# Start-up reordered: the LoRA B factor goes through the common load, transpose and split pipeline, features run first in each chunk, and weight prefetch is shortened

A Trainium2 kernel in raw Bass, reviewed for correctness before it was run.

## The reference

~~~python
import numpy as np
import jax
import jax.numpy as jnp
def _softmax(x, axis=-1):
    return jax.nn.softmax(x, axis=axis)
def _gelu(x):
    return jax.nn.gelu(x, approximate=True)
def _silu(x):
    return jax.nn.silu(x)
def _sigmoid(x):
    return jax.nn.sigmoid(x)
def _layernorm(x, axis=-1, eps=1e-05):
    m = jnp.mean(x, axis=axis, keepdims=True)
    v = jnp.var(x, axis=axis, keepdims=True)
    return (x - m) / jnp.sqrt(v + eps)
def _scatter_add(tgt, idx, src, axis=0):
    return tgt.at[idx].add(src)
def _segment_sum(src, seg, n):
    return jax.ops.segment_sum(src, seg, n)
kernel_name = 'mk_cond_resid_d2_seqx_r4_52c477'
def setup_inputs(seed: int=0):
    np.random.seed(seed)
    _w = jnp.asarray
    def _rec_inputs():
        import jax
        import jax.numpy as jnp
        _rk = jax.random.key(seed)
        x = -0.000125 + 0.9999 * jax.random.normal(jax.random.fold_in(_rk, 1), (8, 256, 1024), jnp.float32)
        _lenS = 256 - jax.random.randint(jax.random.fold_in(_rk, 7), (8,), 0, max(1, 256 // 4) + 1, jnp.int32)
        _lenS2 = 256 - jax.random.randint(jax.random.fold_in(_rk, 8), (8,), 0, max(1, 256 // 4) + 1, jnp.int32)
        itok_B_0_7 = jax.random.randint(jax.random.fold_in(_rk, 11), (8,), 0, 8, jnp.int32)
        itok_B_0_15 = jax.random.randint(jax.random.fold_in(_rk, 12), (8,), 0, 16, jnp.int32)
        return (x, itok_B_0_7, itok_B_0_15)
    x, itok_B_0_7, itok_B_0_15 = _rec_inputs()
    def _L0_cond_setup():
        import jax, jax.numpy as jnp
        import numpy as np
        TOP_K = 2
        LANG_BIAS = 5.0
        SCALING = 32.0 / 16.0
        LANGUAGE_PAD_ID = -1
        key = jax.random.key(seed)
        ks = jax.random.split(key, 6)
        B, T, D, O, E, R = (4, 512, 1024, 1024, 8, 16)
        x = jax.random.normal(ks[0], (B, T, D), dtype=jnp.float32)
        language_ids = jax.random.randint(ks[1], (B,), 0, E).astype(jnp.int64)
        W = jax.random.normal(ks[2], (O, D), dtype=jnp.float32) * (1.0 / np.sqrt(D))
        Wr = jax.random.normal(ks[3], (E, D), dtype=jnp.float32) * (1.0 / np.sqrt(D))
        A = jax.random.normal(ks[4], (E, R, D), dtype=jnp.float32) * (1.0 / np.sqrt(D))
        Bm = jax.random.normal(ks[5], (O, R), dtype=jnp.float32) * 0.0
        Bm = jnp.broadcast_to(Bm, (E, O, R)) + jax.random.normal(ks[5], (E, O, R), dtype=jnp.float32) * 0.02
        return {'x': x, 'language_ids': language_ids, 'W': W, 'Wr': Wr, 'A': A, 'B': Bm}
    _L0_cond_all = _L0_cond_setup()
    _L0_cond_in = {k: v for k, v in _L0_cond_all.items() if k in ('W', 'Wr', 'A', 'B')}
    del _L0_cond_all
    def _L1_cond_setup():
        import jax, jax.numpy as jnp
        import numpy as np
        MAX_LORAS = 16
        IN, OUT = (1024, 1024)
        B, S = (8, 512)
        key = jax.random.key(seed)
        k1, k2, k3 = jax.random.split(key, 3)
        x = jax.random.normal(k1, (B, S, IN), dtype=jnp.float32)
        adapter_ids = jax.random.randint(k2, (B,), 0, MAX_LORAS)
        weight = jax.random.normal(k3, (MAX_LORAS, OUT, IN), dtype=jnp.float32) * 0.02
        return {'x': x, 'adapter_ids': adapter_ids, 'weight': weight}
    _L1_cond_all = _L1_cond_setup()
    _L1_cond_in = {k: v for k, v in _L1_cond_all.items() if k in ('weight',)}
    del _L1_cond_all
    return {'x': x, 'itok_B_0_7': itok_B_0_7, 'itok_B_0_15': itok_B_0_15, 'L0_cond_W': _L0_cond_in['W'], 'L0_cond_Wr': _L0_cond_in['Wr'], 'L0_cond_A': _L0_cond_in['A'], 'L0_cond_B': _L0_cond_in['B'], 'L1_cond_weight': _L1_cond_in['weight']}
def reference(x, itok_B_0_7, itok_B_0_15, L0_cond_W, L0_cond_Wr, L0_cond_A, L0_cond_B, L1_cond_weight):
    import jax
    import jax.numpy as jnp
    def _L0_cond_ref(x, language_ids, W, Wr, A, B):
        import jax, jax.numpy as jnp
        import numpy as np
        TOP_K = 2
        LANG_BIAS = 5.0
        SCALING = 32.0 / 16.0
        LANGUAGE_PAD_ID = -1
        base = jnp.einsum('btd,od->bto', x, W)
        E = Wr.shape[0]
        logits = jnp.einsum('btd,ed->bte', x.astype(jnp.float32), Wr.astype(jnp.float32))
        expert_targets = language_ids
        valid = expert_targets >= 0
        tgt = jnp.where(valid, expert_targets, 0)
        bias = jax.nn.one_hot(tgt, E, dtype=logits.dtype) * LANG_BIAS
        bias = jnp.where(valid[:, None], bias, 0.0)
        logits = logits + bias[:, None, :]
        topw, topi = jax.lax.top_k(logits, TOP_K)
        weights = jax.nn.softmax(topw, axis=-1)
        gates = jnp.sum(jax.nn.one_hot(topi, E, dtype=weights.dtype) * weights[..., None], axis=-2)
        gates = gates.astype(x.dtype)
        h = jnp.einsum('btd,erd->bter', x, A)
        lora_out = jnp.einsum('bter,bte,eor->bto', h, gates, B)
        return base + SCALING * lora_out
    def _L1_cond_ref(x, adapter_ids, weight):
        import jax, jax.numpy as jnp
        import numpy as np
        MAX_LORAS = 16
        IN, OUT = (1024, 1024)
        B, S = (8, 512)
        w = weight[adapter_ids]
        return jnp.einsum('bsi,boi->bso', x, w)
    x = x + _L0_cond_ref(x, itok_B_0_7, L0_cond_W, L0_cond_Wr, L0_cond_A, L0_cond_B)
    x = x + _L1_cond_ref(x, itok_B_0_15, L1_cond_weight)
    return x
_drawn_inputs = setup_inputs
def setup_inputs(seed=0):
    import zlib
    import numpy as np
    out = dict(_drawn_inputs(seed))
    spreads = {}
    factors = {'L0_cond_Wr': 4.977}
    for name, (base, spread) in spreads.items():
        noise = np.random.default_rng([zlib.crc32(name.encode()), seed]).standard_normal(out[name].shape)
        drawn = base * np.exp(spread * noise) if base else spread * noise
        out[name] = jnp.asarray(drawn.astype(out[name].dtype))
    for name, factor in factors.items():
        out[name] = (out[name] * factor).astype(out[name].dtype)
    return out
~~~

## The kernel before

This version passed the check below.

~~~python
import concourse.bass as bass
from concourse import mybir
from contextlib import ExitStack
def cond_resid_kernel(nc, x, lang_ids, adapter_ids, w0, wr, a, b, w1, out):
    F32 = mybir.dt.float32
    F32R = mybir.dt.float32r
    I32 = mybir.dt.int32
    U32 = mybir.dt.uint32
    ALU = mybir.AluOpType
    ACT = mybir.ActivationFunctionType
    NB, T, D = x.shape
    E, R, _ = a.shape
    NA = w1.shape[0]
    P = 128
    Q = 4
    S = P // Q
    DQ = D // Q
    M = D // P
    CH = 512
    NCH = NB * T // CH
    BPC = CH // T
    XT = CH // P
    TT = T // P
    HALF = 512
    KH = HALF // P
    NH = BPC * M // KH
    ER = E * R
    FC = ER + E
    LANG_BIAS = 5.0
    SCALING = 2.0
    WPC = M + BPC * M
    GROUPS = 3
    RING = GROUPS * KH
    RAW = 4
    BANKS = 7
    OUTS = 4
    L1_OUTS = NH * TT
    assert WPC % RING == 0 and ER == P and L1_OUTS % OUTS == 0 and M == 8 and L1_OUTS == 8
    AHEAD = 7
    FIRST = [("x", 0), ("x", 1), ("x", 2), ("x", 3), ("w", 0), ("w", 1), ("a", 0)] + \
        [("w", n) for n in range(2, AHEAD)]
    BEFORE_GATES = [("w", n) for n in range(AHEAD, 14)]
    AFTER_GATES = [("w", 14), ("w", 15)]
    AFTER_L0 = [[], [], [], [], [("w", 16)], [("w", 17)], [("w", 18)], [("w", 19)]]
    def after_l1(j, last):
        if j == 1:
            return [("w", n) for n in range(20, WPC)]
        if last:
            return []
        return {0: [("x", t) for t in range(XT)], 2: [("w", n) for n in range(WPC, WPC + 4)],
                3: [("w", n) for n in range(WPC + 4, WPC + AHEAD)]}[j]
    def body_order(last):
        return (BEFORE_GATES + AFTER_GATES + [t for l in AFTER_L0 for t in l] +
                [t for j in range(NH) for t in after_l1(j, last)])
    N_FIRST = len(FIRST)
    N_BODY = len(body_order(False))
    assert N_FIRST % RAW == 0 and N_BODY % RAW == 0 and N_BODY == WPC + XT
    POS = {False: {t: i for i, t in enumerate(body_order(False))},
           True: {t: i for i, t in enumerate(body_order(True))}}
    FIRST_POS = {t: i for i, t in enumerate(FIRST)}
    x_rows = x.rearrange("n t d -> (n t) d")
    out_rows = out.rearrange("n t d -> (n t) d")
    a_rows = a.rearrange("e r d -> (e r) d")
    w1_rows = w1.rearrange("n o i -> (n o) i")
    b_view = b.rearrange("e (p o) r -> p e (o r)", p=P)
    ctx = ExitStack()
    with ctx:
        def sb(name, shape, dt=F32):
            return ctx.enter_context(nc.sbuf_tensor(name, shape, dt))
        def pb(name, shape):
            return ctx.enter_context(nc.psum_tensor(name, shape, F32))
        def sem(name):
            return ctx.enter_context(nc.semaphore(name))
        xT_hi, xT_lo = sb("xT_hi", [P, M, CH], F32R), sb("xT_lo", [P, M, CH], F32R)
        x1T_hi, x1T_lo = sb("x1T_hi", [P, M, CH], F32R), sb("x1T_lo", [P, M, CH], F32R)
        w_hi, w_lo = sb("w_hi", [P, GROUPS, M, HALF], F32R), sb("w_lo", [P, GROUPS, M, HALF], F32R)
        fac = sb("fac", [P, M, 2, FC], F32R)
        bT_hi, bT_lo = sb("bT_hi", [ER, D], F32R), sb("bT_lo", [ER, D], F32R)
        gT_hi, gT_lo = sb("gT_hi", [ER, CH], F32R), sb("gT_lo", [ER, CH], F32R)
        raw = sb("raw", [P, RAW, D])
        turned = sb("turned", [P, 2, M, P])
        out_stage = sb("out_stage", [P, OUTS, HALF])
        b_raw = out_stage[:, 0:2, :].rearrange("p s (e f) -> p (s e) f", f=M * R)
        b_sorted = out_stage[:, 2:4, :].rearrange("p s (o f) -> p (s o) f", f=ER)
        wr_turned = sb("wr_turned", [P, M, S])
        ident = sb("ident", [P, P])
        iota_i = sb("iota_i", [P, E], I32)
        iota_f = sb("iota_f", [P, E])
        lang_i = sb("lang_i", [P, NB], I32)
        lang_f = sb("lang_f", [P, NB])
        bias = sb("bias", [P, NB, E])
        adapters = sb("adapters", [1, NB], I32)
        logits = sb("logits", [P, XT, E])
        top = sb("top", [P, XT, 8])
        top_i = sb("top_i", [P, XT, 8], U32)
        pick = sb("pick", [P, XT, 2])
        largest = sb("largest", [P, XT])
        drop = sb("drop", [P, XT])
        second = sb("second", [P, XT])
        total = sb("total", [P, XT])
        share = sb("share", [P, XT])
        gate1 = sb("gate1", [P, XT])
        gate2 = sb("gate2", [P, XT])
        hot1 = sb("hot1", [P, XT, E])
        hot2 = sb("hot2", [P, XT, E])
        gates = sb("gates", [P, XT, E])
        h = sb("h", [P, XT, FC])
        gated = sb("gated", [P, XT, ER])
        wr_raw = gated[:, 0:2, :].rearrange("p j f -> p (j f)")
        banks = pb("banks", [P, BANKS, HALF])
        gT_ps = pb("gT_ps", [ER, CH])
        h_ps = banks[:, 0:XT, 0:2 * FC].rearrange("p j (s f) -> p j s f", s=2)
        bT_ps = banks[:, 0:2, :].rearrange("p k f -> p (k f)")
        def l0_bank(k):
            return (XT + k) % BANKS
        def l1_bank(n):
            return (XT + M + n) % BANKS
        raw_loaded = [sem(f"raw_loaded{s}") for s in range(RAW)]
        small_loaded = sem("small_loaded")
        b_loaded = sem("b_loaded")
        b_sorted_done = sem("b_sorted_done")
        adapters_loaded = sem("adapters_loaded")
        wr_zeroed = sem("wr_zeroed")
        consts = sem("consts")
        ones_added = sem("ones_added")
        transposed = sem("transposed")
        wr_transposed = sem("wr_transposed")
        hi_done = sem("hi_done")
        x_done = sem("x_done")
        w_done = sem("w_done")
        fac_hi_done = sem("fac_hi_done")
        fac_done = sem("fac_done")
        bT_turned = sem("bT_turned")
        bT_hi_done = sem("bT_hi_done")
        bT_done = sem("bT_done")
        w0_used = sem("w0_used")
        h_ready = sem("h_ready")
        h_lo_copied = sem("h_lo_copied")
        gate_steps = sem("gate_steps")
        drop_ready = sem("drop_ready")
        second_ready = sem("second_ready")
        gated_ready = sem("gated_ready")
        gT_turned = sem("gT_turned")
        gT_hi_done = sem("gT_hi_done")
        gT_done = sem("gT_done")
        l0_ready = sem("l0_ready")
        x1_hi_done = sem("x1_hi_done")
        x1_done = sem("x1_done")
        l1_ready = sem("l1_ready")
        l1_copied = sem("l1_copied")
        stored = [sem(f"stored{s}") for s in range(OUTS)]
        setup = sem("setup")
        GATE_STEPS = 10
        def place(item, ch, last):
            return FIRST_POS[item] if ch is None else ch * N_BODY + (N_FIRST + POS[last][item])
        def slot(item, ch, last, n):
            return (FIRST_POS[item] if ch is None else POS[last][item]) % n
        def fills(item, ch, last):
            if ch is None:
                return FIRST_POS[item] // RAW + 1
            return ch * (N_BODY // RAW) + (N_FIRST // RAW + POS[last][item] // RAW + 1)
        def base(ch):
            return 0 if ch is None else ch
        def ring(t, n):
            s = n % RING
            return t[:, s // KH, :, (s % KH) * P:(s % KH + 1) * P]
        def dest(hi, item):
            kind, n = item
            if kind == "x":
                return (xT_hi if hi else xT_lo)[:, :, n * P:(n + 1) * P]
            if kind == "a":
                return fac[:, :, 0 if hi else 1, 0:ER]
            return ring(w_hi if hi else w_lo, n)
        def bT_slices(q):
            src = bT_ps.rearrange("p (o q m s) -> p q m s o", o=M, q=Q, m=M)[:, q]
            return src, lambda t: t[:].rearrange("p (m q s o) -> p q m s o", m=M, q=Q, o=M)[:, q]
        block = ctx.enter_context(nc.Block())
        @block.sync
        def _(sp):
            def rows(item, ch, ids):
                kind, n = item
                if kind == "a":
                    return a_rows[:, :].rearrange("(q s) d -> s q d", s=S)
                if kind == "x":
                    t0 = n * P if ch is None else ch * CH + (CH + n * P)
                    return x_rows[bass.ds(t0, P), :].rearrange("(q s) d -> s q d", s=S)
                if n < M or n >= WPC:
                    return w0.rearrange("(q m s) d -> m s q d", m=M, s=S)[n % WPC]
                row, m = (n - M) // M, (n - M) % M
                return w1_rows[bass.ds(ids[row] * D, D), :].rearrange("(q m s) d -> m s q d", m=M, s=S)[m]
            def load(item, ch, last, ids=None):
                s = slot(item, ch, last, RAW)
                n = place(item, ch, last)
                if ch is not None or n >= RAW:
                    sp.wait_ge(transposed, n - (RAW - 1))
                src = rows(item, ch, ids)
                for c in range(Q):
                    sp.dma_start(raw[c * S:(c + 1) * S, s, :].rearrange("p (q j) -> p q j", q=Q),
                                 src[:, :, c * DQ:(c + 1) * DQ]).then_inc(raw_loaded[s], 16)
            for item in FIRST:
                load(item, None, False)
            sp.wait_ge(adapters_loaded, 16)
            def body(ch, last):
                ids = [sp.value_load(adapters[0:1, bass.ds(ch * BPC + r, 1)], min_val=0, max_val=NA - 1)
                       for r in range(BPC)]
                for item in body_order(last):
                    load(item, ch, last, ids)
            with sp.Fori(0, NCH - 1) as ch:
                body(ch, False)
            body(NCH - 1, True)
        @block.gpsimd
        def _(pool):
            nc.gpsimd.memset(wr_raw, 0.0).then_inc(wr_zeroed, 1)
            nc.gpsimd.memset(ident[:], 0.0).then_inc(consts, 1)
            nc.gpsimd.iota(iota_i[:], [[1, E]], base=0, channel_multiplier=0).then_inc(consts, 1)
            pool.wait_ge(consts, 1)
            nc.gpsimd.affine_select(out=ident[:], in_=ident[:], compare_op=ALU.not_equal, fill=1.0, base=0,
                                    pattern=[[-1, P]], channel_multiplier=1).then_inc(consts, 1)
            pool.wait_ge(consts, 3)
            pool.wait_ge(b_loaded, 16)
            nc.gpsimd.tensor_copy(b_sorted.rearrange("p o (e r) -> p e o r", e=E),
                                  b_raw.rearrange("p e (o r) -> p e o r", r=R)).then_inc(b_sorted_done, 1)
            def add_ones(item, ch, last):
                kind, n = item
                if kind != "w":
                    return
                m = n % WPC % M
                s = slot(item, ch, last, RAW)
                spot = raw[:, s, :].rearrange("p (q j) -> p q j", q=Q)[:, :, m * S:(m + 1) * S]
                pool.wait_ge(raw_loaded[s], fills(item, ch, last) * (Q * 16))
                nc.gpsimd.tensor_tensor(spot, spot, ident[:].rearrange("p (q j) -> p q j", q=Q), ALU.add)\
                    .then_inc(ones_added, 1)
            for item in FIRST:
                add_ones(item, None, False)
            def body(ch, last):
                for item in body_order(last):
                    add_ones(item, ch, last)
            with pool.Fori(0, NCH - 1) as ch:
                body(ch, False)
            body(NCH - 1, True)
        @block.vector
        def _(dve):
            def two_before(item, ch, last):
                order, at = (FIRST, FIRST_POS[item]) if ch is None else (body_order(last), POS[last][item])
                return order[at - 2] if at >= 2 else None if ch is None else ("w", AHEAD - 2 + at)
            def made(item, ch):
                if item is None:
                    return
                kind, n = item
                if kind == "w":
                    dve.wait_ge(w_done, base(ch) * WPC + (n + 1))
                elif kind == "x":
                    dve.wait_ge(x_done, n + 1 if ch is None else ch * XT + (XT + n + 1))
                else:
                    dve.wait_ge(fac_done, 1)
            def turn(item, ch, last):
                kind, n = item
                s = slot(item, ch, last, RAW)
                if kind == "w":
                    dve.wait_ge(ones_added, base(ch) * WPC + (n + 1))
                else:
                    dve.wait_ge(raw_loaded[s], fills(item, ch, last) * (Q * 16))
                made(two_before(item, ch, last), ch)
                nc.vector.transpose(turned[:, slot(item, ch, last, 2)].rearrange("p m (q s) -> p q m s", q=Q),
                                    raw[:, s, :].rearrange("p (q m j) -> p q m j", q=Q, m=M))\
                    .then_inc(transposed, 1)
            def low(item, ch, last):
                kind, n = item
                dve.wait_ge(hi_done, place(item, ch, last) + 1)
                nc.vector.tensor_tensor(dest(False, item), turned[:, slot(item, ch, last, 2)],
                                        dest(True, item).bitcast(F32), ALU.subtract)\
                    .then_inc({"x": x_done, "w": w_done, "a": fac_done}[kind], 1)
            def make(items, ch, last):
                for before, item in zip([None] + items, items + [None]):
                    if item:
                        turn(item, ch, last)
                    if before:
                        low(before, ch, last)
            make(FIRST[0:7], None, False)
            dve.wait_ge(small_loaded, (Q + 1) * 16)
            nc.vector.transpose(wr_turned[:], wr_raw.rearrange("p (m j) -> p m j", m=M)).then_inc(wr_transposed, 1)
            dve.wait_ge(fac_hi_done, 1)
            nc.vector.tensor_tensor(fac[:, :, 1, ER:FC], wr_turned[:, :, 0:E], fac[:, :, 0, ER:FC].bitcast(F32),
                                    ALU.subtract).then_inc(fac_done, 1)
            dve.wait_ge(consts, 3)
            nc.vector.tensor_copy(iota_f[:], iota_i[:]).then_inc(setup, 1)
            nc.vector.tensor_copy(lang_f[:], lang_i[:]).then_inc(setup, 1)
            dve.wait_ge(setup, 2)
            nc.vector.tensor_tensor(bias[:], iota_f[:].unsqueeze(1).to_broadcast([P, NB, E]),
                                    lang_f[:].unsqueeze(2).to_broadcast([P, NB, E]), ALU.is_equal).then_inc(setup, 1)
            dve.wait_ge(setup, 3)
            nc.vector.tensor_scalar(bias[:], bias[:], LANG_BIAS, None, ALU.mult).then_inc(setup, 1)
            dve.wait_ge(setup, 4)
            dve.wait_ge(bT_hi_done, Q)
            for q in range(Q):
                src, dst = bT_slices(q)
                nc.vector.tensor_tensor(dst(bT_lo), src, dst(bT_hi).bitcast(F32), ALU.subtract).then_inc(bT_done, 1)
            make(FIRST[7:], None, False)
            def make_gates(ch):
                at = lambda k: ch * GATE_STEPS + k
                dve.wait_ge(h_lo_copied, ch + 1)
                nc.vector.tensor_tensor(h[:], h_ps[:, :, 0, :], h[:], ALU.add).then_inc(gate_steps, 1)
                dve.wait_ge(gate_steps, at(1))
                nc.vector.tensor_tensor(
                    logits[:].rearrange("p (r t) e -> p r t e", r=BPC),
                    h[:, :, ER:FC].rearrange("p (r t) e -> p r t e", r=BPC),
                    bias[:, bass.ds(ch * BPC, BPC), :].unsqueeze(2).to_broadcast([P, BPC, TT, E]),
                    ALU.add).then_inc(gate_steps, 1)
                dve.wait_ge(gate_steps, at(2))
                nc.vector.tensor_reduce(largest[:], logits[:], mybir.AxisListType.X, ALU.max)
                for j in range(XT):
                    last_max = nc.vector.max(top[:, j, :], logits[:, j, :])
                last_max.then_inc(gate_steps, 1)
                dve.wait_ge(gate_steps, at(3))
                nc.vector.tensor_tensor(drop[:], top[:, :, 1], largest[:], ALU.subtract).then_inc(drop_ready, 1)
                for j in range(XT):
                    last_index = nc.vector.max_index(top_i[:, j, :], top[:, j, :], logits[:, j, :])
                last_index.then_inc(gate_steps, 1)
                dve.wait_ge(gate_steps, at(4))
                nc.vector.tensor_copy(pick[:], top_i[:, :, 0:2]).then_inc(gate_steps, 1)
                dve.wait_ge(second_ready, ch + 1)
                nc.vector.tensor_scalar(total[:], second[:], 1.0, None, ALU.add).then_inc(gate_steps, 1)
                dve.wait_ge(gate_steps, at(6))
                for hot, k in ((hot1, 0), (hot2, 1)):
                    nc.vector.tensor_tensor(hot[:], iota_f[:].unsqueeze(1).to_broadcast([P, XT, E]),
                                            pick[:, :, k:k + 1].to_broadcast([P, XT, E]), ALU.is_equal)
                nc.vector.reciprocal(share[:], total[:]).then_inc(gate_steps, 1)
                dve.wait_ge(gate_steps, at(7))
                nc.vector.tensor_scalar(gate1[:], share[:], SCALING, None, ALU.mult)
                nc.vector.scalar_tensor_tensor(out=gate2[:], in0=second[:], scalar=SCALING, in1=share[:],
                                               op0=ALU.mult, op1=ALU.mult).then_inc(gate_steps, 1)
                dve.wait_ge(gate_steps, at(8))
                for hot, gate in ((hot1, gate1), (hot2, gate2)):
                    last_hot = nc.vector.tensor_tensor(hot[:], hot[:], gate[:].unsqueeze(2).to_broadcast([P, XT, E]),
                                                       ALU.mult)
                last_hot.then_inc(gate_steps, 1)
                dve.wait_ge(gate_steps, at(9))
                nc.vector.tensor_tensor(gates[:], hot1[:], hot2[:], ALU.add).then_inc(gate_steps, 1)
                dve.wait_ge(gate_steps, at(10))
                nc.vector.tensor_tensor(gated[:].rearrange("p j (e r) -> p j e r", e=E),
                                        h[:, :, 0:ER].rearrange("p j (e r) -> p j e r", e=E),
                                        gates[:].unsqueeze(3).to_broadcast([P, XT, E, R]),
                                        ALU.mult).then_inc(gated_ready, 1)
            def x1_low(k, ch):
                dve.wait_ge(x1_hi_done, ch * M + (k + 1))
                nc.vector.tensor_tensor(x1T_lo[:, k, :], banks[:, l0_bank(k), :], x1T_hi[:, k, :].bitcast(F32),
                                        ALU.subtract).then_inc(x1_done, 1)
            def body(ch, last):
                make(BEFORE_GATES, ch, last)
                make_gates(ch)
                dve.wait_ge(gT_hi_done, ch + 1)
                nc.vector.tensor_tensor(gT_lo[:], gT_ps[:], gT_hi[:].bitcast(F32), ALU.subtract).then_inc(gT_done, 1)
                make(AFTER_GATES, ch, last)
                for k in range(M):
                    x1_low(k, ch)
                    make(AFTER_L0[k], ch, last)
                for j in range(NH):
                    make(after_l1(j, last), ch, last)
            with dve.Fori(0, NCH - 1) as ch:
                body(ch, False)
            body(NCH - 1, True)
        @block.scalar
        def _(act):
            nc.scalar.sem_inc(l1_copied, L1_OUTS)
            for s in range(OUTS):
                nc.scalar.sem_inc(stored[s], 16)
            def high(item, ch, last):
                kind, n = item
                act.wait_ge(transposed, place(item, ch, last) + 1)
                if kind == "w" and ch is not None:
                    old = n - RING
                    if 0 <= old < M:
                        act.wait_ge(w0_used, ch * M + (old + 1))
                    else:
                        old_half = (old % WPC - M) // KH
                        since = 0 if old < 0 else L1_OUTS
                        act.wait_ge(l1_ready, ch * L1_OUTS + (since + (old_half + 1) * TT))
                elif kind == "x" and ch is not None:
                    act.wait_ge(w0_used, ch * M + M)
                nc.scalar.activation(dest(True, item), turned[:, slot(item, ch, last, 2)], ACT.Copy)\
                    .then_inc(hi_done, 1)
            high(FIRST[0], None, False)
            act.wait_ge(wr_zeroed, 1)
            for c in range(Q):
                act.dma_start(wr_raw[c * S:c * S + E, :], wr[:, c * DQ:(c + 1) * DQ]).then_inc(small_loaded, 16)
            act.dma_start(lang_i[:], lang_ids.partition_broadcast(P)).then_inc(small_loaded, 16)
            act.dma_start(adapters[:], adapter_ids.unsqueeze(0)).then_inc(adapters_loaded, 16)
            act.dma_start(b_raw, b_view).then_inc(b_loaded, 16)
            for item in FIRST[1:7]:
                high(item, None, False)
            act.wait_ge(wr_transposed, 1)
            nc.scalar.activation(fac[:, :, 0, ER:FC], wr_turned[:, :, 0:E], ACT.Copy).then_inc(fac_hi_done, 1)
            act.wait_ge(bT_turned, 1)
            for q in range(Q):
                src, dst = bT_slices(q)
                nc.scalar.activation(dst(bT_hi), src, ACT.Copy).then_inc(bT_hi_done, 1)
            for item in FIRST[7:]:
                high(item, None, False)
            def x1_high(k, ch):
                act.wait_ge(l0_ready, ch * M + (k + 1))
                nc.scalar.activation(x1T_hi[:, k, :], banks[:, l0_bank(k), :], ACT.Copy).then_inc(x1_hi_done, 1)
            def put_out(j, t, ch):
                n = j * TT + t
                row, half = j // (NH // BPC), j % (NH // BPC)
                s = n % OUTS
                fill = ch * (L1_OUTS // OUTS) + n // OUTS
                act.wait_ge(l1_ready, ch * L1_OUTS + (L1_OUTS + n + 1))
                act.wait_ge(stored[s], fill * 16 + 16)
                nc.scalar.activation(out_stage[:, s, :].rearrange("p (q k s) -> p q k s", q=Q, k=KH),
                                     banks[:, l1_bank(n), :].rearrange("p (k q s) -> p q k s", q=Q, k=KH),
                                     ACT.Copy).then_inc(l1_copied, 1)
                act.wait_ge(l1_copied, ch * L1_OUTS + (L1_OUTS + n + 1))
                dst = out_rows[bass.ds(ch * CH + (row * T + t * P), P), :]\
                    .rearrange("p (q h f) -> h p q f", q=Q, h=D // HALF)[half]
                act.dma_start(dst, out_stage[:, s, :].rearrange("p (q f) -> p q f", q=Q)).then_inc(stored[s], 16)
            def body(ch, last):
                for item in BEFORE_GATES:
                    high(item, ch, last)
                act.wait_ge(h_ready, ch + 1)
                nc.scalar.activation(h[:], h_ps[:, :, 1, :], ACT.Copy).then_inc(h_lo_copied, 1)
                act.wait_ge(drop_ready, ch + 1)
                nc.scalar.activation(second[:], drop[:], ACT.Exp).then_inc(second_ready, 1)
                act.wait_ge(gT_turned, ch + 1)
                nc.scalar.activation(gT_hi[:], gT_ps[:], ACT.Copy).then_inc(gT_hi_done, 1)
                for item in AFTER_GATES:
                    high(item, ch, last)
                for k in range(M):
                    x1_high(k, ch)
                    for item in AFTER_L0[k]:
                        high(item, ch, last)
                for j in range(NH):
                    items = after_l1(j, last)
                    for t in range(TT):
                        for item in items[t * len(items) // TT:(t + 1) * len(items) // TT]:
                            high(item, ch, last)
                        put_out(j, t, ch)
            with act.Fori(0, NCH - 1) as ch:
                body(ch, False)
            body(NCH - 1, True)
            for s in range(OUTS):
                act.wait_ge(stored[s], NCH * (L1_OUTS // OUTS) * 16 + 16)
        @block.tensor
        def _(pe):
            nc.tensor.sem_inc(l1_ready, L1_OUTS)
            pe.wait_ge(consts, 3)
            pe.wait_ge(b_sorted_done, 1)
            for o in range(M):
                turn_b = nc.tensor.transpose(bT_ps[:, o * P:(o + 1) * P], b_sorted[:, o, :], ident[:])
            turn_b.then_inc(bT_turned, 1)
            def products(ps, st_hi, st_lo, mv_hi, mv_lo, start, stop):
                nc.tensor.matmul(ps, st_hi, mv_hi, start=start, stop=False)
                nc.tensor.matmul(ps, st_hi, mv_lo, start=False, stop=False)
                return nc.tensor.matmul(ps, st_lo, mv_hi, start=False, stop=stop)
            def features(ch):
                pe.wait_ge(fac_done, 2)
                pe.wait_ge(bT_done, Q)
                for j in range(XT):
                    n = (j - XT - M) % BANKS
                    pe.wait_ge(l1_copied, ch * L1_OUTS + (n + 1))
                    t = slice(j * P, (j + 1) * P)
                    for m in range(M):
                        nc.tensor.matmul(banks[:, j, 0:2 * FC], xT_hi[:, m, t],
                                         fac[:, m, :, :].rearrange("p s f -> p (s f)"), start=m == 0, stop=False)
                        mm = nc.tensor.matmul(banks[:, j, 0:FC], xT_lo[:, m, t], fac[:, m, 0, :],
                                              start=False, stop=m == M - 1)
                mm.then_inc(h_ready, 1)
            def base_tile(k, ch):
                pe.wait_ge(w_done, ch * WPC + (k + 1))
                old = k + XT - BANKS
                if old < 0:
                    n = max(n for n in range(L1_OUTS) if l1_bank(n) == l0_bank(k))
                    pe.wait_ge(l1_copied, ch * L1_OUTS + (n + 1))
                elif old < XT:
                    pe.wait_ge(gate_steps, ch * GATE_STEPS + 1)
                else:
                    pe.wait_ge(x1_done, ch * M + (old - XT + 1))
                hi, lo = ring(w_hi, k), ring(w_lo, k)
                for m in range(M):
                    mm = products(banks[:, l0_bank(k), :], hi[:, m, :], lo[:, m, :], xT_hi[:, m, :], xT_lo[:, m, :],
                                  m == 0, False)
                mm.then_inc(w0_used, 1)
            def lora_tile(k):
                c = slice(k * P, (k + 1) * P)
                products(banks[:, l0_bank(k), :], bT_hi[:, c], bT_lo[:, c], gT_hi[:], gT_lo[:], False, True)\
                    .then_inc(l0_ready, 1)
            def body(ch, last):
                pe.wait_ge(x_done, (ch + 1) * XT)
                base_tile(0, ch)
                base_tile(1, ch)
                features(ch)
                base_tile(2, ch)
                pe.wait_ge(gated_ready, ch + 1)
                for j in range(XT):
                    turn_g = nc.tensor.transpose(gT_ps[:, j * P:(j + 1) * P], gated[:, j, :], ident[:])
                turn_g.then_inc(gT_turned, 1)
                base_tile(3, ch)
                pe.wait_ge(gT_done, ch + 1)
                for k in range(4):
                    lora_tile(k)
                for k in range(4, M):
                    base_tile(k, ch)
                    lora_tile(k)
                for j in range(NH):
                    row, g = j // (NH // BPC), (M // KH + j) % GROUPS
                    pe.wait_ge(w_done, ch * WPC + (M + (j + 1) * KH))
                    for t in range(TT):
                        n = j * TT + t
                        if n >= BANKS:
                            pe.wait_ge(l1_copied, ch * L1_OUTS + (L1_OUTS + n - BANKS + 1))
                        tok = slice(row * T + t * P, row * T + (t + 1) * P)
                        for m in range(M):
                            if j == 0 and t == 0:
                                pe.wait_ge(x1_done, ch * M + max(m + 1, M - BANKS + 1))
                            mm = products(banks[:, l1_bank(n), :], x1T_hi[:, m, tok], x1T_lo[:, m, tok],
                                          w_hi[:, g, m, :], w_lo[:, g, m, :], m == 0, m == M - 1)
                        mm.then_inc(l1_ready, 1)
            with pe.Fori(0, NCH - 1) as ch:
                body(ch, False)
            body(NCH - 1, True)
_INS = ['x', 'itok_B_0_7', 'itok_B_0_15', 'L0_cond_W', 'L0_cond_Wr', 'L0_cond_A', 'L0_cond_B', 'L1_cond_weight']
_OUTS = [((8, 256, 1024), 'float32')]
def kernel(**inputs):
    import numpy as _np
    import concourse.bacc as _bacc
    from concourse import mybir as _mybir
    from concourse.bass_utils import run_bass_kernel_spmd as _run
    nc = _bacc.Bacc("TRN2", target_bir_lowering=False, num_devices=1, dynamic_dma_scratch_size=1024)
    arrays, args = {}, []
    for name in _INS:
        a = _np.ascontiguousarray(inputs[name])
        arrays[f"in_{name}_dram"] = a
        args.append(nc.dram_tensor(f"in_{name}_dram", a.shape, _mybir.dt.from_np(a.dtype), kind="ExternalInput").ap())
    for i, (shape, dtype) in enumerate(_OUTS):
        dt = _mybir.dt.from_np(_np.dtype(dtype))
        args.append(nc.dram_tensor(f"out_{i}_dram", shape, dt, kind="ExternalOutput").ap())
    cond_resid_kernel(nc, *args)
    r = _run(nc, [arrays], core_ids=[0])
    got = tuple(r.results[0][f"out_{i}_dram"] for i in range(len(_OUTS)))
    return got[0]
~~~

## The change

The change shortens the time to the first matmul. B now comes in as one more item of the load ring and is turned by 32x32 VectorE block transposes instead of a GpSimd reorder plus TensorE transposes. The small loads move to the sync queue, and Wr is fetched and split right after A so that the router and LoRA features can begin as each token tile lands. Only three W0 tiles are fetched ahead, with the other weight tiles spread over the gate, L0 and L1 phases of each chunk.

~~~diff
--- before.py
+++ after.py
@@ -35,35 +35,35 @@
     BANKS = 7
     OUTS = 4
     L1_OUTS = NH * TT
     assert WPC % RING == 0 and ER == P and L1_OUTS % OUTS == 0 and M == 8 and L1_OUTS == 8
-    AHEAD = 7
-    FIRST = [("x", 0), ("x", 1), ("x", 2), ("x", 3), ("w", 0), ("w", 1), ("a", 0)] + \
-        [("w", n) for n in range(2, AHEAD)]
-    BEFORE_GATES = [("w", n) for n in range(AHEAD, 14)]
-    AFTER_GATES = [("w", 14), ("w", 15)]
-    AFTER_L0 = [[], [], [], [], [("w", 16)], [("w", 17)], [("w", 18)], [("w", 19)]]
+    AHEAD = 3
+    FIRST = [("x", 0), ("a", 0)] + [("x", j) for j in range(1, XT)] + [("w", 0), ("b", 0), ("w", 1), ("w", 2)]
+    AFTER_GATES = [("w", 3), ("w", 4)]
+    AFTER_GATED = [("w", 5), ("w", 6), ("w", 7)]
+    AFTER_L0 = [[], [], [("w", 8), ("w", 9)], [("w", 10), ("w", 11)], [("w", 12), ("w", 13)], [("w", 14), ("w", 15)],
+                [("w", 16), ("w", 17)], []]
     def after_l1(j, last):
-        if j == 1:
-            return [("w", n) for n in range(20, WPC)]
-        if last:
-            return []
-        return {0: [("x", t) for t in range(XT)], 2: [("w", n) for n in range(WPC, WPC + 4)],
-                3: [("w", n) for n in range(WPC + 4, WPC + AHEAD)]}[j]
+        own = [[18, 19], [20, 21], [22, 23], []][j]
+        tokens = [[0, 1], [2, 3], [], []][j]
+        following = [[], [], [0, 1], [2]][j]
+        return [("w", n) for n in own] + ([] if last else [("x", t) for t in tokens] +
+                                          [("w", WPC + n) for n in following])
     def body_order(last):
-        return (BEFORE_GATES + AFTER_GATES + [t for l in AFTER_L0 for t in l] +
+        return (AFTER_GATES + AFTER_GATED + [t for l in AFTER_L0 for t in l] +
                 [t for j in range(NH) for t in after_l1(j, last)])
     N_FIRST = len(FIRST)
     N_BODY = len(body_order(False))
-    assert N_FIRST % RAW == 0 and N_BODY % RAW == 0 and N_BODY == WPC + XT
+    assert N_BODY % RAW == 0 and N_BODY == WPC + XT
+    assert FIRST[-2:] == [(kind, n % WPC) for kind, n in body_order(False)[-2:]]
     POS = {False: {t: i for i, t in enumerate(body_order(False))},
            True: {t: i for i, t in enumerate(body_order(True))}}
     FIRST_POS = {t: i for i, t in enumerate(FIRST)}
     x_rows = x.rearrange("n t d -> (n t) d")
     out_rows = out.rearrange("n t d -> (n t) d")
     a_rows = a.rearrange("e r d -> (e r) d")
     w1_rows = w1.rearrange("n o i -> (n o) i")
-    b_view = b.rearrange("e (p o) r -> p e (o r)", p=P)
+    b_pairs = b.rearrange("(c e) (s k) r -> c s e (k r)", c=Q, s=S)
     ctx = ExitStack()
     with ctx:
         def sb(name, shape, dt=F32):
             return ctx.enter_context(nc.sbuf_tensor(name, shape, dt))
@@ -79,10 +79,8 @@
         gT_hi, gT_lo = sb("gT_hi", [ER, CH], F32R), sb("gT_lo", [ER, CH], F32R)
         raw = sb("raw", [P, RAW, D])
         turned = sb("turned", [P, 2, M, P])
         out_stage = sb("out_stage", [P, OUTS, HALF])
-        b_raw = out_stage[:, 0:2, :].rearrange("p s (e f) -> p (s e) f", f=M * R)
-        b_sorted = out_stage[:, 2:4, :].rearrange("p s (o f) -> p (s o) f", f=ER)
         wr_turned = sb("wr_turned", [P, M, S])
         ident = sb("ident", [P, P])
         iota_i = sb("iota_i", [P, E], I32)
         iota_f = sb("iota_f", [P, E])
@@ -109,17 +107,14 @@
         wr_raw = gated[:, 0:2, :].rearrange("p j f -> p (j f)")
         banks = pb("banks", [P, BANKS, HALF])
         gT_ps = pb("gT_ps", [ER, CH])
         h_ps = banks[:, 0:XT, 0:2 * FC].rearrange("p j (s f) -> p j s f", s=2)
-        bT_ps = banks[:, 0:2, :].rearrange("p k f -> p (k f)")
         def l0_bank(k):
             return (XT + k) % BANKS
         def l1_bank(n):
             return (XT + M + n) % BANKS
         raw_loaded = [sem(f"raw_loaded{s}") for s in range(RAW)]
         small_loaded = sem("small_loaded")
-        b_loaded = sem("b_loaded")
-        b_sorted_done = sem("b_sorted_done")
         adapters_loaded = sem("adapters_loaded")
         wr_zeroed = sem("wr_zeroed")
         consts = sem("consts")
         ones_added = sem("ones_added")
@@ -129,10 +124,8 @@
         x_done = sem("x_done")
         w_done = sem("w_done")
         fac_hi_done = sem("fac_hi_done")
         fac_done = sem("fac_done")
-        bT_turned = sem("bT_turned")
-        bT_hi_done = sem("bT_hi_done")
         bT_done = sem("bT_done")
         w0_used = sem("w0_used")
         h_ready = sem("h_ready")
         h_lo_copied = sem("h_lo_copied")
@@ -153,13 +146,13 @@
         GATE_STEPS = 10
         def place(item, ch, last):
             return FIRST_POS[item] if ch is None else ch * N_BODY + (N_FIRST + POS[last][item])
         def slot(item, ch, last, n):
-            return (FIRST_POS[item] if ch is None else POS[last][item]) % n
+            return (FIRST_POS[item] if ch is None else N_FIRST + POS[last][item]) % n
         def fills(item, ch, last):
             if ch is None:
                 return FIRST_POS[item] // RAW + 1
-            return ch * (N_BODY // RAW) + (N_FIRST // RAW + POS[last][item] // RAW + 1)
+            return ch * (N_BODY // RAW) + ((N_FIRST + POS[last][item]) // RAW + 1)
         def base(ch):
             return 0 if ch is None else ch
         def ring(t, n):
             s = n % RING
@@ -167,14 +160,13 @@
         def dest(hi, item):
             kind, n = item
             if kind == "x":
                 return (xT_hi if hi else xT_lo)[:, :, n * P:(n + 1) * P]
+            if kind == "b":
+                return (bT_hi if hi else bT_lo)[:].rearrange("p (m f) -> p m f", m=M)
             if kind == "a":
                 return fac[:, :, 0 if hi else 1, 0:ER]
             return ring(w_hi if hi else w_lo, n)
-        def bT_slices(q):
-            src = bT_ps.rearrange("p (o q m s) -> p q m s o", o=M, q=Q, m=M)[:, q]
-            return src, lambda t: t[:].rearrange("p (m q s o) -> p q m s o", m=M, q=Q, o=M)[:, q]
         block = ctx.enter_context(nc.Block())
         @block.sync
         def _(sp):
             def rows(item, ch, ids):
@@ -192,14 +184,25 @@
                 s = slot(item, ch, last, RAW)
                 n = place(item, ch, last)
                 if ch is not None or n >= RAW:
                     sp.wait_ge(transposed, n - (RAW - 1))
-                src = rows(item, ch, ids)
+                src = None if item[0] == "b" else rows(item, ch, ids)
                 for c in range(Q):
+                    if src is None:
+                        sp.dma_start(raw[c * S:(c + 1) * S, s, :].rearrange("p (e f) -> p e f", e=E // Q),
+                                     b_pairs[c]).then_inc(raw_loaded[s], 16)
+                        continue
                     sp.dma_start(raw[c * S:(c + 1) * S, s, :].rearrange("p (q j) -> p q j", q=Q),
                                  src[:, :, c * DQ:(c + 1) * DQ]).then_inc(raw_loaded[s], 16)
             for item in FIRST:
                 load(item, None, False)
+                if item == ("a", 0):
+                    sp.wait_ge(wr_zeroed, 1)
+                    for c in range(Q):
+                        sp.dma_start(wr_raw[c * S:c * S + E, :], wr[:, c * DQ:(c + 1) * DQ]).then_inc(small_loaded, 16)
+                elif item == ("x", XT - 1):
+                    sp.dma_start(lang_i[:], lang_ids.partition_broadcast(P)).then_inc(small_loaded, 16)
+                    sp.dma_start(adapters[:], adapter_ids.unsqueeze(0)).then_inc(adapters_loaded, 16)
             sp.wait_ge(adapters_loaded, 16)
             def body(ch, last):
                 ids = [sp.value_load(adapters[0:1, bass.ds(ch * BPC + r, 1)], min_val=0, max_val=NA - 1)
                        for r in range(BPC)]
@@ -216,11 +219,8 @@
             pool.wait_ge(consts, 1)
             nc.gpsimd.affine_select(out=ident[:], in_=ident[:], compare_op=ALU.not_equal, fill=1.0, base=0,
                                     pattern=[[-1, P]], channel_multiplier=1).then_inc(consts, 1)
             pool.wait_ge(consts, 3)
-            pool.wait_ge(b_loaded, 16)
-            nc.gpsimd.tensor_copy(b_sorted.rearrange("p o (e r) -> p e o r", e=E),
-                                  b_raw.rearrange("p e (o r) -> p e o r", r=R)).then_inc(b_sorted_done, 1)
             def add_ones(item, ch, last):
                 kind, n = item
                 if kind != "w":
                     return
@@ -241,9 +241,9 @@
         @block.vector
         def _(dve):
             def two_before(item, ch, last):
                 order, at = (FIRST, FIRST_POS[item]) if ch is None else (body_order(last), POS[last][item])
-                return order[at - 2] if at >= 2 else None if ch is None else ("w", AHEAD - 2 + at)
+                return order[at - 2] if at >= 2 else None if ch is None else FIRST[N_FIRST - 2 + at]
             def made(item, ch):
                 if item is None:
                     return
                 kind, n = item
@@ -251,52 +251,57 @@
                     dve.wait_ge(w_done, base(ch) * WPC + (n + 1))
                 elif kind == "x":
                     dve.wait_ge(x_done, n + 1 if ch is None else ch * XT + (XT + n + 1))
                 else:
-                    dve.wait_ge(fac_done, 1)
+                    dve.wait_ge({"a": fac_done, "b": bT_done}[kind], 1)
             def turn(item, ch, last):
                 kind, n = item
                 s = slot(item, ch, last, RAW)
                 if kind == "w":
                     dve.wait_ge(ones_added, base(ch) * WPC + (n + 1))
                 else:
                     dve.wait_ge(raw_loaded[s], fills(item, ch, last) * (Q * 16))
                 made(two_before(item, ch, last), ch)
+                if kind == "b":
+                    nc.vector.transpose(turned[:, slot(item, ch, last, 2)].rearrange("p m (q k) -> p k q m", q=Q),
+                                        raw[:, s, :].rearrange("p (e k r) -> p k e r", e=E // Q, r=R))\
+                        .then_inc(transposed, 1)
+                    return
                 nc.vector.transpose(turned[:, slot(item, ch, last, 2)].rearrange("p m (q s) -> p q m s", q=Q),
                                     raw[:, s, :].rearrange("p (q m j) -> p q m j", q=Q, m=M))\
                     .then_inc(transposed, 1)
             def low(item, ch, last):
                 kind, n = item
                 dve.wait_ge(hi_done, place(item, ch, last) + 1)
                 nc.vector.tensor_tensor(dest(False, item), turned[:, slot(item, ch, last, 2)],
                                         dest(True, item).bitcast(F32), ALU.subtract)\
-                    .then_inc({"x": x_done, "w": w_done, "a": fac_done}[kind], 1)
+                    .then_inc({"x": x_done, "w": w_done, "a": fac_done, "b": bT_done}[kind], 1)
             def make(items, ch, last):
                 for before, item in zip([None] + items, items + [None]):
                     if item:
                         turn(item, ch, last)
                     if before:
                         low(before, ch, last)
-            make(FIRST[0:7], None, False)
-            dve.wait_ge(small_loaded, (Q + 1) * 16)
+            turn(FIRST[0], None, False)
+            turn(FIRST[1], None, False)
+            low(FIRST[0], None, False)
+            dve.wait_ge(small_loaded, Q * 16)
             nc.vector.transpose(wr_turned[:], wr_raw.rearrange("p (m j) -> p m j", m=M)).then_inc(wr_transposed, 1)
+            low(FIRST[1], None, False)
             dve.wait_ge(fac_hi_done, 1)
             nc.vector.tensor_tensor(fac[:, :, 1, ER:FC], wr_turned[:, :, 0:E], fac[:, :, 0, ER:FC].bitcast(F32),
                                     ALU.subtract).then_inc(fac_done, 1)
+            make(FIRST[2:], None, False)
             dve.wait_ge(consts, 3)
+            dve.wait_ge(small_loaded, (Q + 1) * 16)
             nc.vector.tensor_copy(iota_f[:], iota_i[:]).then_inc(setup, 1)
             nc.vector.tensor_copy(lang_f[:], lang_i[:]).then_inc(setup, 1)
             dve.wait_ge(setup, 2)
             nc.vector.tensor_tensor(bias[:], iota_f[:].unsqueeze(1).to_broadcast([P, NB, E]),
                                     lang_f[:].unsqueeze(2).to_broadcast([P, NB, E]), ALU.is_equal).then_inc(setup, 1)
             dve.wait_ge(setup, 3)
             nc.vector.tensor_scalar(bias[:], bias[:], LANG_BIAS, None, ALU.mult).then_inc(setup, 1)
             dve.wait_ge(setup, 4)
-            dve.wait_ge(bT_hi_done, Q)
-            for q in range(Q):
-                src, dst = bT_slices(q)
-                nc.vector.tensor_tensor(dst(bT_lo), src, dst(bT_hi).bitcast(F32), ALU.subtract).then_inc(bT_done, 1)
-            make(FIRST[7:], None, False)
             def make_gates(ch):
                 at = lambda k: ch * GATE_STEPS + k
                 dve.wait_ge(h_lo_copied, ch + 1)
                 nc.vector.tensor_tensor(h[:], h_ps[:, :, 0, :], h[:], ALU.add).then_inc(gate_steps, 1)
@@ -345,13 +350,13 @@
                 dve.wait_ge(x1_hi_done, ch * M + (k + 1))
                 nc.vector.tensor_tensor(x1T_lo[:, k, :], banks[:, l0_bank(k), :], x1T_hi[:, k, :].bitcast(F32),
                                         ALU.subtract).then_inc(x1_done, 1)
             def body(ch, last):
-                make(BEFORE_GATES, ch, last)
                 make_gates(ch)
+                make(AFTER_GATES, ch, last)
                 dve.wait_ge(gT_hi_done, ch + 1)
                 nc.vector.tensor_tensor(gT_lo[:], gT_ps[:], gT_hi[:].bitcast(F32), ALU.subtract).then_inc(gT_done, 1)
-                make(AFTER_GATES, ch, last)
+                make(AFTER_GATED, ch, last)
                 for k in range(M):
                     x1_low(k, ch)
                     make(AFTER_L0[k], ch, last)
                 for j in range(NH):
@@ -378,24 +383,13 @@
                 elif kind == "x" and ch is not None:
                     act.wait_ge(w0_used, ch * M + M)
                 nc.scalar.activation(dest(True, item), turned[:, slot(item, ch, last, 2)], ACT.Copy)\
                     .then_inc(hi_done, 1)
-            high(FIRST[0], None, False)
-            act.wait_ge(wr_zeroed, 1)
-            for c in range(Q):
-                act.dma_start(wr_raw[c * S:c * S + E, :], wr[:, c * DQ:(c + 1) * DQ]).then_inc(small_loaded, 16)
-            act.dma_start(lang_i[:], lang_ids.partition_broadcast(P)).then_inc(small_loaded, 16)
-            act.dma_start(adapters[:], adapter_ids.unsqueeze(0)).then_inc(adapters_loaded, 16)
-            act.dma_start(b_raw, b_view).then_inc(b_loaded, 16)
-            for item in FIRST[1:7]:
+            for item in FIRST[0:2]:
                 high(item, None, False)
             act.wait_ge(wr_transposed, 1)
             nc.scalar.activation(fac[:, :, 0, ER:FC], wr_turned[:, :, 0:E], ACT.Copy).then_inc(fac_hi_done, 1)
-            act.wait_ge(bT_turned, 1)
-            for q in range(Q):
-                src, dst = bT_slices(q)
-                nc.scalar.activation(dst(bT_hi), src, ACT.Copy).then_inc(bT_hi_done, 1)
-            for item in FIRST[7:]:
+            for item in FIRST[2:]:
                 high(item, None, False)
             def x1_high(k, ch):
                 act.wait_ge(l0_ready, ch * M + (k + 1))
                 nc.scalar.activation(x1T_hi[:, k, :], banks[:, l0_bank(k), :], ACT.Copy).then_inc(x1_hi_done, 1)
@@ -413,17 +407,17 @@
                 dst = out_rows[bass.ds(ch * CH + (row * T + t * P), P), :]\
                     .rearrange("p (q h f) -> h p q f", q=Q, h=D // HALF)[half]
                 act.dma_start(dst, out_stage[:, s, :].rearrange("p (q f) -> p q f", q=Q)).then_inc(stored[s], 16)
             def body(ch, last):
-                for item in BEFORE_GATES:
-                    high(item, ch, last)
                 act.wait_ge(h_ready, ch + 1)
                 nc.scalar.activation(h[:], h_ps[:, :, 1, :], ACT.Copy).then_inc(h_lo_copied, 1)
                 act.wait_ge(drop_ready, ch + 1)
                 nc.scalar.activation(second[:], drop[:], ACT.Exp).then_inc(second_ready, 1)
+                for item in AFTER_GATES:
+                    high(item, ch, last)
                 act.wait_ge(gT_turned, ch + 1)
                 nc.scalar.activation(gT_hi[:], gT_ps[:], ACT.Copy).then_inc(gT_hi_done, 1)
-                for item in AFTER_GATES:
+                for item in AFTER_GATED:
                     high(item, ch, last)
                 for k in range(M):
                     x1_high(k, ch)
                     for item in AFTER_L0[k]:
@@ -442,22 +436,18 @@
         @block.tensor
         def _(pe):
             nc.tensor.sem_inc(l1_ready, L1_OUTS)
             pe.wait_ge(consts, 3)
-            pe.wait_ge(b_sorted_done, 1)
-            for o in range(M):
-                turn_b = nc.tensor.transpose(bT_ps[:, o * P:(o + 1) * P], b_sorted[:, o, :], ident[:])
-            turn_b.then_inc(bT_turned, 1)
             def products(ps, st_hi, st_lo, mv_hi, mv_lo, start, stop):
                 nc.tensor.matmul(ps, st_hi, mv_hi, start=start, stop=False)
                 nc.tensor.matmul(ps, st_hi, mv_lo, start=False, stop=False)
                 return nc.tensor.matmul(ps, st_lo, mv_hi, start=False, stop=stop)
             def features(ch):
                 pe.wait_ge(fac_done, 2)
-                pe.wait_ge(bT_done, Q)
                 for j in range(XT):
                     n = (j - XT - M) % BANKS
                     pe.wait_ge(l1_copied, ch * L1_OUTS + (n + 1))
+                    pe.wait_ge(x_done, ch * XT + (j + 1))
                     t = slice(j * P, (j + 1) * P)
                     for m in range(M):
                         nc.tensor.matmul(banks[:, j, 0:2 * FC], xT_hi[:, m, t],
                                          fac[:, m, :, :].rearrange("p s f -> p (s f)"), start=m == 0, stop=False)
@@ -483,22 +473,21 @@
                 c = slice(k * P, (k + 1) * P)
                 products(banks[:, l0_bank(k), :], bT_hi[:, c], bT_lo[:, c], gT_hi[:], gT_lo[:], False, True)\
                     .then_inc(l0_ready, 1)
             def body(ch, last):
-                pe.wait_ge(x_done, (ch + 1) * XT)
+                features(ch)
                 base_tile(0, ch)
                 base_tile(1, ch)
-                features(ch)
-                base_tile(2, ch)
                 pe.wait_ge(gated_ready, ch + 1)
                 for j in range(XT):
                     turn_g = nc.tensor.transpose(gT_ps[:, j * P:(j + 1) * P], gated[:, j, :], ident[:])
                 turn_g.then_inc(gT_turned, 1)
-                base_tile(3, ch)
+                base_tile(2, ch)
+                pe.wait_ge(bT_done, 1)
                 pe.wait_ge(gT_done, ch + 1)
-                for k in range(4):
+                for k in range(3):
                     lora_tile(k)
-                for k in range(4, M):
+                for k in range(3, M):
                     base_tile(k, ch)
                     lora_tile(k)
                 for j in range(NH):
                     row, g = j // (NH // BPC), (M // KH + j) % GROUPS
~~~

## The check

The check is the build for the chip, then a run in the instruction-level simulator with its race detector on. The run must end, and the outputs must be finite and agree with the reference within bounds. The ways it can end:

A. it passes
B. a data race: two accesses to the same memory (SBUF, PSUM or DRAM) that nothing orders, a PSUM bank conflict among them
C. a semaphore race: a wait that different increments can meet, or an increment or clear that is not ordered with a wait and can change what the wait sees
D. deadlock or hang: instructions wait on each other for ever, whether the build finds the cycle, the simulator stops, or the run times out
E. NaN or inf turns up in an output or on the way
F. wrong values: finite, but they differ from the reference by more than the check allows
G. a read of memory that was never written or still holds another tile's data, or an access out of bounds
H. the build refuses the kernel: no space, an operand or instruction that the hardware rules do not allow, or a check of the builder such as low-precision accumulation
I. the chip stops the program with an error

## The review, before the run

**Order and ring counts.** `FIRST` is x0, a0, x1, x2, x3, w0, b0, w1, w2, so `N_FIRST` is 9. The body has 21 w, 4 x and 3 next-chunk w items, which is 28.
- Places are `ch*28 + 9 + POS`. Since 28 is divisible by 4 and 2, `slot` and `fills` agree with place%4 and place//4+1.
- The load wait `transposed >= n-3` covers the previous user of the slot.
- `two_before` at body positions 0 and 1 gives w1 and w2. For later chunks, `ch*24+2` and `ch*24+3` are exactly w25 and w26 of the previous body.
- `ones_added` skips b and still counts n+1. SP, Pool, DVE and ACT all walk the same order.

**B layout.** The load puts b[2c+e, 32s+k, r] at partition 32c+s, column 512e+16k+r. Block k transposes 32 s values against 32 (e,r) values. The result lands at partition 16(2c+e)+r, column 128m+32q+k, with s=8q+m. That is output q*256+m*32+k, the order the old `bT_slices` gave. The two APs differ in shape, [128,32,2,16] against [128,32,4,8], but have equal counts and three free dims. A builder that insists on equal shapes would refuse this.

**Weight ring.**
- w12..w19 wait on `w0_used` 1..8, and those base tiles run before the loads need them.
- w20..w23 wait for L1 half 0, and w24..w26 for half 1.
- Negative `old` values map to the previous chunk's halves.
- Each L1 half's weights are made before PE needs them, so no cycle appears.

**PSUM.**
- Features use banks 0..3 after `l1_copied` n=2..5.
- Base tiles 0, 1 and 2 use banks 4, 5 and 6 after n=6, 7 and 1.
- Base tiles 3..6 wait for `gate_steps` 1, and tile 7 waits for `x1_done` 1.
- Removing `bT_ps` removes a user of banks 0 and 1.

**Tokens, B and factors.** Features wait `x_done >= ch*4+j+1` tile by tile, so all four tiles are present before base tile 0. The xT overwrite waits for all eight `w0_used`. `bT_done` is raised once, after both halves of B, and PE waits for it before the first `lora_tile`. Both `fac_done` increments come from DVE in program order.

**Small loads: the place that deserves the least trust.** `small_loaded` is raised by five DMAs, four for `wr_raw` and one for `lang_i`. The old code waited once for all five, 80. The new code waits in two steps:
- `dve.wait_ge(small_loaded, Q * 16)`, which is 64, before reading `wr_raw`;
- `(Q + 1) * 16`, which is 80, before reading `lang_i`.

The first wait is sound only if the lang DMA cannot contribute in place of a Wr load. SP issues lang after the load of x3. That load is place 4 and waits only for `transposed >= 1`, the turn of x0. DVE does that turn well before its wait for 64, and nothing makes SP wait for the Wr DMAs. All five can therefore be in flight together.

Three Wr loads plus lang give 48+16=64, and so do partial engine counts from all five. The wait can then pass while part of `wr_raw` has not landed. Sharing the sync queue does not help. The Trainium skill's "DMA: Bandwidth & Descriptors" says completion is not FIFO per issuing engine, and that two DMAs in flight on one semaphore can satisfy a count early.

Elsewhere the kernel avoids this: `raw_loaded` and `stored` are per slot, `adapters_loaded` is separate, and each wait takes everything outstanding. Simulated timing may well give correct values, but a detector working on ordering should object. Lang can get its own semaphore, or be issued after DVE has passed the Wr wait. If the detector treats one queue as ordered, this suspicion falls away and the version passes.

**Numerics.** The hi/lo split of B matches that of the other operands, and the product terms are unchanged.

Chances: A 22%, B 6%, C 58%, D 3%, E 1%, F 2%, G 1%, H 6%, I 1%.

Forecast: C

## The result

The version failed with a semaphore race.

~~~text
SemaphoreRace: SP (I-78) increments semaphore 104:small_loaded from 64 to 80 and is not ordered after DVE (I-1209)'s wait for it >= 64, which can be met by SP (I-61) (incremented it to 16), SP (I-62) (incremented it to 32), SP (I-63) (incremented it to 48), SP (I-64) (incremented it to 64) and also by SP (I-62) (incremented it to 32), SP (I-63) (incremented it to 48), SP (I-64) (incremented it to 64) and this update: on hardware the wait may pass after either.
~~~

## The repair

A later version passed the same check. Against the failing version:

~~~diff
--- before.py
+++ after.py
@@ -113,7 +113,8 @@
         def l1_bank(n):
             return (XT + M + n) % BANKS
         raw_loaded = [sem(f"raw_loaded{s}") for s in range(RAW)]
-        small_loaded = sem("small_loaded")
+        wr_loaded = sem("wr_loaded")
+        lang_loaded = sem("lang_loaded")
         adapters_loaded = sem("adapters_loaded")
         wr_zeroed = sem("wr_zeroed")
         consts = sem("consts")
@@ -198,9 +199,9 @@
                 if item == ("a", 0):
                     sp.wait_ge(wr_zeroed, 1)
                     for c in range(Q):
-                        sp.dma_start(wr_raw[c * S:c * S + E, :], wr[:, c * DQ:(c + 1) * DQ]).then_inc(small_loaded, 16)
+                        sp.dma_start(wr_raw[c * S:c * S + E, :], wr[:, c * DQ:(c + 1) * DQ]).then_inc(wr_loaded, 16)
                 elif item == ("x", XT - 1):
-                    sp.dma_start(lang_i[:], lang_ids.partition_broadcast(P)).then_inc(small_loaded, 16)
+                    sp.dma_start(lang_i[:], lang_ids.partition_broadcast(P)).then_inc(lang_loaded, 16)
                     sp.dma_start(adapters[:], adapter_ids.unsqueeze(0)).then_inc(adapters_loaded, 16)
             sp.wait_ge(adapters_loaded, 16)
             def body(ch, last):
@@ -284,7 +285,7 @@
             turn(FIRST[0], None, False)
             turn(FIRST[1], None, False)
             low(FIRST[0], None, False)
-            dve.wait_ge(small_loaded, Q * 16)
+            dve.wait_ge(wr_loaded, Q * 16)
             nc.vector.transpose(wr_turned[:], wr_raw.rearrange("p (m j) -> p m j", m=M)).then_inc(wr_transposed, 1)
             low(FIRST[1], None, False)
             dve.wait_ge(fac_hi_done, 1)
@@ -292,7 +293,7 @@
                                     ALU.subtract).then_inc(fac_done, 1)
             make(FIRST[2:], None, False)
             dve.wait_ge(consts, 3)
-            dve.wait_ge(small_loaded, (Q + 1) * 16)
+            dve.wait_ge(lang_loaded, 16)
             nc.vector.tensor_copy(iota_f[:], iota_i[:]).then_inc(setup, 1)
             nc.vector.tensor_copy(lang_f[:], lang_i[:]).then_inc(setup, 1)
             dve.wait_ge(setup, 2)
~~~

## Why

**The fault.** The change moves the small loads to the sync queue and splits one wait in two, while one semaphore still counts both the Wr loads and the language-id load. In the `FIRST` loop, SP issues four Wr loads after `("a", 0)`, each ending in `.then_inc(small_loaded, 16)`. After `("x", XT - 1)` it issues the language-id load, `sp.dma_start(lang_i[:], lang_ids.partition_broadcast(P)).then_inc(small_loaded, 16)`, on the same semaphore.

DVE then waits twice:
- `dve.wait_ge(small_loaded, Q * 16)`, which is 64, before it transposes `wr_raw`;
- `dve.wait_ge(small_loaded, (Q + 1) * 16)`, which is 80, before it copies `lang_i`.

The value 64 is meant to mean "all four Wr loads". Five DMAs of 16 can raise the semaphore, so any four of them make 64. The tool prints two such sets: SP I-61 to I-64, and I-62, I-63, I-64 together with I-78. By the code, the first four are the Wr loads and I-78 is the language load.

**Nothing holds the fifth load back until the wait for 64 has passed.** The language load follows the load of `("x", 3)`, which is place 4 in `FIRST`. That load waits for `transposed >= n - (RAW - 1)`, which is 4 - 3 = 1. DVE raises `transposed` to 1 in `turn(FIRST[0], None, False)`, ahead of its wait for 64 in program order. So SP may issue the language load while DVE still stands at that wait, which is the tool's "not ordered after". Nothing that SP waits for before the language load depends on the Wr loads having landed.

The version before used the same five increments on one semaphore and was sound. Its only wait was `dve.wait_ge(small_loaded, (Q + 1) * 16)`, the full total, which only all five can reach.

**The repair.** It replaces `small_loaded` with `wr_loaded` and `lang_loaded`. The Wr loads raise the first and the language load the second. DVE waits `dve.wait_ge(wr_loaded, Q * 16)` and `dve.wait_ge(lang_loaded, 16)`.

Each wait now equals everything its semaphore ever receives: 4 x 16 = 64 and 1 x 16 = 16. All of these loads stand outside the chunk loop, so neither semaphore is raised again. This is a cure, because `wr_loaded` at 64 can only mean that all four Wr loads have landed.

Every changed line of the repair belongs to this split. `adapters_loaded` already had its own semaphore and stays as it was. The new order of loads, the B path and the shorter prefetch are untouched, and the repaired version passes with them.

**An alternative, not run.** One semaphore could stay if the language load were issued after the load of `("b", 0)`. That load is place 6 and waits for `transposed >= 3`. The third such increment is the turn of `FIRST[2]`, which DVE reaches only after its wait for 64.

**What is not settled.** No output values of the failing version are shown, so it is unknown whether its simulated numbers were right.

## On a chip

It could do harm: the skill page on DMA says that DMAs on one engine and queue need not complete in order, and that two in flight on one semaphore can meet a count before the first has landed. DVE could then transpose a `wr_raw` with part of Wr missing; by the code those bytes would normally still be the zeros of `nc.gpsimd.memset(wr_raw, 0.0)`, so router logits and gates could come out finite and wrong. No chip run is shown.

## The review in hindsight

The review forecast C and named the very wait the tool reports. The deciding step was to count the increments against the first threshold, "Three Wr loads plus lang give 48+16=64", and to look for an edge that would hold the fifth load back. It found only `transposed >= 1`, which DVE satisfies before its wait. The set it names is the kind the tool prints: three Wr loads plus the language load.

Its first remedy, a semaphore for the language load, is what the repair does. Its second, to issue that load after DVE has passed the Wr wait, was not run.

The one condition it left open about this wait was whether the detector treats one queue as ordered. The message closes that: all five increments come from SP, and the detector still lets I-78 count in place of I-61. The other open doubt, the differing shapes of the two access patterns in the B transpose, came to nothing, since the repaired version keeps that transpose and passes.

## What to carry to other kernels

When a wait for a semaphore's full total is split into a partial wait and a later full wait, list every DMA that can raise the semaphore before the partial wait passes. If any other mix of their increments reaches the threshold, partial engine counts included, the count no longer says which data has landed, and issue order on one queue does not help. Give each group that is waited for separately its own semaphore and wait for all that is outstanding on it, or let the later DMA be issued only after an event that follows the first wait.
